# A change to a kernel

A Trainium2 kernel in raw Bass. Each change is traced through the code before it is run; then its result is given, and at the end why.

## The inputs

From the reference program:

~~~python
kernel_name = 'mk_gnn_preln_d1_gnn_r8_8e445e'
_drawn_inputs = setup_inputs
def setup_inputs(seed: int=0):
    np.random.seed(seed)
    _w = jnp.asarray
    def _rec_inputs():
        import jax
        import jax.numpy as jnp
        _gk = jax.random.key(seed)
        x = -0.000202 + 1 * jax.random.normal(jax.random.fold_in(_gk, 1), (12500, 64), jnp.float32)
        src = jax.random.randint(jax.random.fold_in(_gk, 2), (400000,), 0, 12500, jnp.int32)
        dst = jnp.minimum((12500 * jax.random.uniform(jax.random.fold_in(_gk, 3), (400000,)) ** 2.0).astype(jnp.int32), 99999)
        _o = jnp.argsort(dst, stable=True)
        src = src[_o]
        dst = dst[_o]
        edge_weight1 = -0.000414295 + 0.999828 * jax.random.normal(jax.random.fold_in(_gk, 12), (400000, 1), jnp.float32)
        return (x, src, dst, edge_weight1)
    x, src, dst, edge_weight1 = _rec_inputs()
    def _L0_gnn_setup():
        import jax, jax.numpy as jnp
        import numpy as np
        N_NODES = 12500
        N_EDGES = 200000
        IN_FEATS = 64
        OUT_FEATS = 64
        EDGE_FEATS = 1
        key = jax.random.key(seed)
        ks = jax.random.split(key, 6)
        h = jax.random.normal(ks[0], (N_NODES, IN_FEATS), dtype=jnp.float32)
        e = jax.random.normal(ks[1], (N_EDGES, EDGE_FEATS), dtype=jnp.float32)
        src = jax.random.randint(ks[2], (N_EDGES,), 0, N_NODES, dtype=jnp.int32)
        dst = jax.random.randint(ks[3], (N_EDGES,), 0, N_NODES, dtype=jnp.int32)
        cat_dim = 2 * IN_FEATS + EDGE_FEATS
        W1 = jax.random.normal(ks[4], (cat_dim, OUT_FEATS), dtype=jnp.float32) / np.sqrt(cat_dim)
        b1 = jnp.zeros((OUT_FEATS,), dtype=jnp.float32)
        W2 = jax.random.normal(ks[5], (OUT_FEATS, OUT_FEATS), dtype=jnp.float32) / np.sqrt(OUT_FEATS)
        b2 = jnp.zeros((OUT_FEATS,), dtype=jnp.float32)
        return {'h': h, 'e': e, 'src': src, 'dst': dst, 'W1': W1, 'b1': b1, 'W2': W2, 'b2': b2}
    _L0_gnn_all = _L0_gnn_setup()
    _L0_gnn_in = {k: v for k, v in _L0_gnn_all.items() if k in ('W1', 'b1', 'W2', 'b2')}
    del _L0_gnn_all
    return {'x': x, 'src': src, 'dst': dst, 'edge_weight1': edge_weight1, 'L0_gnn_W1': _L0_gnn_in['W1'], 'L0_gnn_b1': _L0_gnn_in['b1'], 'L0_gnn_W2': _L0_gnn_in['W2'], 'L0_gnn_b2': _L0_gnn_in['b2']}
def setup_inputs(seed=0):
    import zlib
    import numpy as np
    out = dict(_drawn_inputs(seed))
    spreads = {'L0_gnn_b1': (0.0, 0.1), 'L0_gnn_b2': (0.0, 0.1)}
    factors = {'edge_weight1': 4.986}
    for name, (base, spread) in spreads.items():
        noise = np.random.default_rng([zlib.crc32(name.encode()), seed]).standard_normal(out[name].shape)
        drawn = base * np.exp(spread * noise) if base else spread * noise
        out[name] = jnp.asarray(drawn.astype(out[name].dtype))
    for name, factor in factors.items():
        out[name] = (out[name] * factor).astype(out[name].dtype)
    return out
~~~

## The kernel

This version passes the check below. Parts that the changes do not touch are left out, as marked.

~~~python
import concourse.bass as bass
from concourse import mybir
from contextlib import ExitStack
def preln_gnn_layer(nc, x, src_cols, dst_cols, edge_cols, dst_flat, w1, b1, w2, b2, consts, out,
                    NODES, EDGES):
    fp32, bf16, i32 = mybir.dt.float32, mybir.dt.bfloat16, mybir.dt.int32
    ALU, ACT, AX = mybir.AluOpType, mybir.ActivationFunctionType, mybir.AxisListType
    ds = bass.ds
    P = 128
    F = 64
    TILES = EDGES // P
    WINDOWS = -(-NODES // P)
    TAIL = NODES - (WINDOWS - 1) * P
    EXTRA = WINDOWS - 1
    VISITS = TILES + EXTRA
    G = 6
    SLOTS = 3
    BATCHES = VISITS // G
    TURNS = BATCHES // SLOTS
    assert TILES * P == EDGES and BATCHES * G == VISITS and TURNS * SLOTS == BATCHES
    TILE_TURNS = TILES // (SLOTS * G)
    assert TILE_TURNS * SLOTS * G + G <= TILES and EXTRA < TILE_TURNS - 1
    COLS = VISITS + G
    GROUP = 8
    GROUPS = -(-WINDOWS // GROUP)
    EPS = 1e-5
    FAR = float(1 << 20)
    CHECK_P = 125
    CHECK_N = EDGES // CHECK_P
    assert CHECK_P * CHECK_N == EDGES and WINDOWS % 2 == 0
    SORT_SLOTS = 5
    SORT_TURNS = TILES // SORT_SLOTS
    assert SORT_SLOTS * SORT_TURNS == TILES
    def group_windows(g):
        return min(GROUP, WINDOWS - g * GROUP)
    a_table = nc.dram_tensor("a_table", (WINDOWS * P, F), fp32).ap()
    sorted_src = nc.dram_tensor("sorted_src", (EDGES, 1), i32).ap()
    sorted_dst = nc.dram_tensor("sorted_dst", (EDGES, 1), i32).ap()
    sorted_edge = nc.dram_tensor("sorted_edge", (EDGES, 1), fp32).ap()
    a_rows = a_table.rearrange("(w p) f -> p w f", p=P)
    with ExitStack() as ctx:
        def sb(name, shape, dt):
            return ctx.enter_context(nc.sbuf_tensor(name, shape, dt))
        def pb(name, shape, dt):
            return ctx.enter_context(nc.psum_tensor(name, shape, dt))
        def sem(name):
            return ctx.enter_context(nc.semaphore(name))
        cst = sb("cst", [P, 3 * P + 1], fp32)
        ident = cst[:, 0:P]
        iota = cst[:, P:2 * P]
        before = cst[:, 2 * P:3 * P]
        next_first = cst[:, 3 * P:3 * P + 1]
        ones = sb("ones", [P, P], fp32)
        ident_bf = sb("ident_bf", [P, P], bf16)
        eps_col = sb("eps_col", [P, 1], fp32)
        w1a = sb("w1a", [P, P], fp32)
        w1b = sb("w1b", [P, P], fp32)
        w2d = sb("w2d", [P, P], fp32)
        we_rows = sb("we_rows", [P, F], fp32)
        b1_rows = sb("b1_rows", [P, F], fp32)
        b2_rows = sb("b2_rows", [P, F], fp32)
        node_buf = sb("node_buf", [P, WINDOWS * (F + 1)], fp32)
        x_sb = node_buf[:, 0:WINDOWS * F].rearrange("p (w f) -> p w f", f=F)
        ends = sb("ends", [P, 2 * COLS], i32)
        dst_sb = ends[:, 0:COLS]
        src_sb = ends[:, COLS:2 * COLS]
        x_again = ends[:, 0:WINDOWS * F].bitcast(fp32).rearrange("p (w f) -> p w f", f=F)
        EARLY = COLS // (GROUP * F) * GROUP
        edge_sb = sb("edge_sb", [P, COLS], fp32)
        base_sb = sb("base_sb", [P, COLS], i32)
        rel_sb = base_sb[:, :].bitcast(fp32)
        win_row = sb("win_row", [1, G + COLS], i32)
        acc = [sb("acc", [P, WINDOWS, F + 1], fp32)[:, :, :], node_buf[:, :].rearrange("p (w f) -> p w f", f=F + 1)]
        b_table = sb("b_table", [P, WINDOWS, 3, F], bf16)
        stat = sb("stat", [P, 5, WINDOWS], fp32)
        viol = sb("viol", [P, 1], fp32)
# ... lines 77 to 83 left out
        loop_buf = sb("loop_buf", [P, 3, SLOTS * G * F], fp32)
        ew, pre, rest = (loop_buf[:, n, :].rearrange("p (s g f) -> p s g f", s=SLOTS, g=G) for n in range(3))
        a_stage = a_edge[:, :, :, :].rearrange("p s g f -> p (s g f)")[:, 0:2 * GROUP * F].rearrange("p (s n) -> p s n", s=2)
        square = loop_buf[:, 0, 0:2 * GROUP * F].rearrange("p (s n) -> p s n", s=2)
        b_rest = loop_buf[:, 1:3, :].rearrange("p a n -> p (a n)")[:, 0:3 * GROUP * F].rearrange("p (s n) -> p s n", s=3)
# ... lines 89 to 93 left out
        check_a = acc[0].rearrange("p w f -> p (w f)")[0:CHECK_P, 0:CHECK_N + 1].bitcast(i32)
        check_b = b_table[:, :, :, :].rearrange("p w s f -> p (w s f)").bitcast(fp32)[0:CHECK_P, 0:CHECK_N]
        h_t = x_sb[:, :, :].rearrange("p w f -> p (w f)").rearrange("p (k n) -> p k n", n=P)
        sums = b_table[:, :, :, :].rearrange("p w s f -> p (w s f)").bitcast(fp32)[:, 0:WINDOWS * F]
        less = b_table[:, :, :, :].rearrange("p w s f -> p (w s f)").bitcast(fp32)
        bank = [pb(f"bank{i}", [P, 512], fp32) for i in range(7)]
# ... lines 100 to 102 left out
        s_cst = sem("s_cst")
        s_setup = sem("s_setup")
        s_x = [sem(f"s_x{i}") for i in range(2)]
        s_x_again = sem("s_x_again")
        s_flat = sem("s_flat")
        s_src = sem("s_src")
        s_dst = sem("s_dst")
        s_edge = sem("s_edge")
        s_base = sem("s_base")
        s_viol = sem("s_viol")
        s_violsum = sem("s_violsum")
        s_flag = sem("s_flag")
        s_ln = sem("s_ln")
        s_sq = sem("s_sq")
        s_std = sem("s_std")
        s_h = sem("s_h")
        s_ht_ps = sem("s_ht_ps")
        s_ht = sem("s_ht")
        s_a_ps = sem("s_a_ps")
        s_a_sb = sem("s_a_sb")
        s_a_out = [sem(f"s_a_out{i}") for i in range(2)]
        s_b_ps = sem("s_b_ps")
        s_bfull = sem("s_bfull")
        s_bhi = sem("s_bhi")
        s_brest = sem("s_brest")
        s_bmid = sem("s_bmid")
        s_blo = sem("s_blo")
        s_prep = sem("s_prep")
# ... lines 131 to 133 left out
        s_tables = sem("s_tables")
# ... lines 135 to 149 left out
        s_acc = sem("s_acc")
# ... lines 151 to 197 left out
        def vector_sort(dve):
# ... lines 199 to 210 left out
            STEPS = 7
# ... lines 212 to 251 left out
        def load_windows(eng, regs, first):
            eng.reg_load(regs, win_row[0:1, ds(first, G)])
            return [eng.snap(r, min_val=0, max_val=WINDOWS - 1) for r in regs]
        def a_table_done(eng):
            for i in range(2):
                eng.wait_ge(s_a_out[i], 16 * len(range(i, GROUPS, 2)))
        block = ctx.enter_context(nc.Block())
        @block.sync
        def _(sp):
            sp.dma_start(cst[:, :], consts).then_inc(s_cst, 16)
            full = x[0:(WINDOWS - 1) * P, :].rearrange("(w p) f -> p w f", p=P)
            for g in range(GROUPS):
                n = group_windows(g)
                if g >= 2:
                    sp.wait_ge(s_x[g % 2], 16 * (g // 2))
                if g == GROUPS - 1:
                    sp.wait_ge(s_setup, 1)
                    if n > 1:
                        sp.dma_start(x_sb[:, g * GROUP:WINDOWS - 1, :], full[:, g * GROUP:WINDOWS - 1, :]).then_inc(s_x[g % 2], 16)
                    sp.dma_start(x_sb[0:TAIL, WINDOWS - 1, :], x[(WINDOWS - 1) * P:NODES, :]).then_inc(s_x[g % 2], 16)
                else:
                    sp.dma_start(x_sb[:, g * GROUP:g * GROUP + n, :], full[:, g * GROUP:g * GROUP + n, :]).then_inc(s_x[g % 2], 16)
            for g in range(GROUPS):
                n = group_windows(g)
                sp.wait_ge(s_a_sb, g + 1)
                sp.dma_start(a_rows[:, g * GROUP:g * GROUP + n, :],
                             a_stage[:, g % 2, 0:n * F].rearrange("p (w f) -> p w f", f=F)).then_inc(s_a_out[g % 2], 16)
            sp.wait_ge(s_tables, 1)
            def load_indices(turn, slot):
                sp.dma_start(idx[:, slot, :], src_sb[:, ds((turn * SLOTS + slot) * G, G)]).then_inc(s_idx[slot], 16)
            def load_turn(turn):
                for slot in range(SLOTS):
                    sp.wait_ge(s_gather[slot], turn * (16 * G))
                    load_indices(turn, slot)
            for slot in range(SLOTS):
# ... lines 287 to 306 left out
            for g in range(GROUPS):
# ... lines 308 to 314 left out
                if last:
                    sp.dma_start(out[(WINDOWS - 1) * P:NODES, :], x_again[0:TAIL, WINDOWS - 1, :]).then_inc(s_out, 16)
            sp.wait_ge(s_out, 16 * (GROUPS + 1))
        @block.scalar
        def _(act):
            act.wait_ge(s_setup, 1)
            for k in range(2):
                act.dma_start(w1a[k * F:(k + 1) * F, k * F:(k + 1) * F], w1[0:F, :]).then_inc(s_cst, 16)
                act.dma_start(w1b[k * F:(k + 1) * F, k * F:(k + 1) * F], w1[F:2 * F, :]).then_inc(s_cst, 16)
                act.dma_start(w2d[k * F:(k + 1) * F, k * F:(k + 1) * F], w2).then_inc(s_cst, 16)
            act.dma_start(we_rows[:, :], w1[2 * F:2 * F + 1, :].partition_broadcast(P) if False else w1[2 * F:2 * F + 1, :].to_broadcast([P, F])).then_inc(s_cst, 16)
            act.dma_start(b1_rows[:, :], b1.unsqueeze(0).to_broadcast([P, F])).then_inc(s_cst, 16)
            act.dma_start(b2_rows[:, :], b2.unsqueeze(0).to_broadcast([P, F])).then_inc(s_cst, 16)
            rows = dst_flat.rearrange("(p n) -> p n", p=CHECK_P)
            act.dma_start(check_a[:, 0:CHECK_N], rows).then_inc(s_flat, 16)
            with nc.allow_non_contiguous_dma("one value a row"):
                act.dma_start(check_a[0:CHECK_P - 1, CHECK_N:CHECK_N + 1], rows[1:CHECK_P, 0:1]).then_inc(s_flat, 16)
            act.dma_start(base_sb[:, 0:TILES], dst_cols[0:1, :].to_broadcast([P, TILES])).then_inc(s_base, 16)
            act.dma_start(dst_sb[:, 0:TILES], dst_cols).then_inc(s_dst, 16)
            act.dma_start(src_sb[:, 0:TILES], src_cols).then_inc(s_src, 16)
            act.dma_start(edge_sb[:, 0:TILES], edge_cols).then_inc(s_edge, 16)
            for g in range(GROUPS):
                n = group_windows(g)
                w = slice(g * GROUP, g * GROUP + n)
                act.wait_ge(s_ln, 3 * g + 2 if False else 5 * g + 3)
                if g >= 2:
                    act.wait_ge(s_ln, 5 * (g - 2) + 4)
                nc.scalar.activation(square[:, g % 2, 0:n * F], x_sb[:, w, :].rearrange("p w f -> p (w f)"), ACT.Square).then_inc(s_sq, 1)
                act.wait_ge(s_ln, 5 * g + 4)
                nc.scalar.activation(stat[:, 3, w], stat[:, 2, w], ACT.Sqrt, bias=eps_col[:, :], scale=1.0 / F).then_inc(s_std, 1)
            for g in range(GROUPS):
                n = group_windows(g)
                act.wait_ge(s_ht_ps, g + 1)
                nc.scalar.copy(h_t[:, g * 4:g * 4 + n // 2, :].rearrange("p k n -> p (k n)"), bank[g % 2][:, 0:n * F]).then_inc(s_ht, 1)
                act.wait_ge(s_a_ps, g + 1)
                if g >= 2:
                    act.wait_ge(s_a_out[g % 2], 16 * (g // 2))
                nc.scalar.copy(a_stage[:, g % 2, 0:n * F], bank[2 + g % 2][:, 0:n * F]).then_inc(s_a_sb, 1)
            for g in range(GROUPS):
                n = group_windows(g)
                w = slice(g * GROUP, g * GROUP + n)
                act.wait_ge(s_bfull, g + 1)
                nc.scalar.copy(b_table[:, w, 0, :], b_rest[:, 0, 0:n * F].rearrange("p (w f) -> p w f", f=F)).then_inc(s_bhi, 1)
                act.wait_ge(s_brest, g + 1)
                nc.scalar.copy(b_table[:, w, 1, :], b_rest[:, 1, 0:n * F].rearrange("p (w f) -> p w f", f=F)).then_inc(s_bmid, 1)
            def one_hot_out(batch, slot):
                act.wait_ge(s_t, batch + 1)
                nc.scalar.copy(onehot_t[:, slot, :, :], bank_t[slot]).then_inc(s_oht, 1)
            act.wait_ge(s_tables, 1)
            one_hot_out(0, 0)
            with act.Fori(0, TURNS) as turn:
                for slot in range(SLOTS):
                    batch = turn * SLOTS + slot
                    act.wait_ge(s_pre, batch + 1)
                    nc.scalar.activation(r_hi[:, slot, :, 0:F], pre[:, slot, :, :], ACT.Relu).then_inc(s_hi, 1)
                    act.wait_ge(s_rest, batch + 1)
                    nc.scalar.copy(r_mid[:, slot, :, :], rest[:, slot, :, :]).then_inc(s_mid, 1)
                    one_hot_out(batch + 1, (slot + 1) % SLOTS)
            for g in range(GROUPS):
                n = group_windows(g)
                act.wait_ge(s_ft_ps, g + 1)
                nc.scalar.copy(sums[:, g * GROUP * F:(g * GROUP + n) * F], bank[g % 2][:, 0:n * F]).then_inc(s_ft, 1)
        @block.gpsimd
        def _(pool):
            pool.wait_ge(s_flag, 1)
            unsorted = pool.value_load(flag[0:1, 0:1], min_val=0, max_val=1)
            with pool.If(unsorted):
                pool_sort(pool)
            a_table_done(pool)
            used = pool.alloc_register("used")
            pool.reg_mov(used, 1)
            def gather(turn, slot, first):
                pool.wait_ge(s_idx[slot], (turn + 1) * 16)
                if not first:
                    pool.wait_ge(s_u, used)
                    pool.reg_alu(used, used, 1, ALU.add)
                for v in range(G):
                    pool.indirect_dma_start(a_edge[:, slot, v, :], None, a_table,
                                            bass.IndirectOffsetOnAxis(idx[:, slot, v:v + 1], 0)).then_inc(s_gather[slot], 16)
            for slot in range(SLOTS):
                gather(0, slot, True)
            with pool.Fori(1, TURNS) as turn:
                for slot in range(SLOTS):
                    gather(turn, slot, False)
            pool.wait_ge(s_acc, G * (BATCHES + 1) + 2)
            for g in range(GROUPS):
                n = group_windows(g)
                w = slice(g * GROUP, g * GROUP + n)
                nc.gpsimd.tensor_tensor(sums[:, g * GROUP * F:(g * GROUP + n) * F].rearrange("p (w f) -> p w f", f=F), acc[0][:, w, 0:F], acc[1][:, w, 0:F], ALU.add).then_inc(s_sums, 1)
        @block.vector
        def _(dve):
            nc.vector.memset(w1a[:, :], 0.0)
            nc.vector.memset(w1b[:, :], 0.0)
            nc.vector.memset(w2d[:, :], 0.0)
            nc.vector.memset(x_sb[F:P, WINDOWS - 1, :], 0.0)
            nc.vector.memset(check_a[96:CHECK_P, CHECK_N:CHECK_N + 1], NODES)
            nc.vector.memset(eps_col[:, :], EPS)
            nc.vector.memset(ones[:, :], 1.0).then_inc(s_setup, 1)
            dve.wait_ge(s_cst, 16 * 10)
            nc.vector.tensor_copy(ident_bf[:, :], ident).then_inc(s_setup, 1)
            for g in range(GROUPS):
                n = group_windows(g)
                w = slice(g * GROUP, g * GROUP + n)
                many = [P, n, F]
                dve.wait_ge(s_x[g % 2], 16 * (g // 2 + 1) if g < GROUPS - 1 else 16 * (g // 2 + 1 + (n > 1)))
                nc.vector.tensor_reduce(stat[:, 0, w], x_sb[:, w, :], AX.X, ALU.add).then_inc(s_ln, 1)
                dve.wait_ge(s_ln, 5 * g + 1)
                nc.vector.tensor_scalar(stat[:, 1, w], stat[:, 0, w], 1.0 / F, None, ALU.mult).then_inc(s_ln, 1)
                dve.wait_ge(s_ln, 5 * g + 2)
                nc.vector.tensor_tensor(x_sb[:, w, :], x_sb[:, w, :], stat[:, 1, w].unsqueeze(2).to_broadcast(many), ALU.subtract).then_inc(s_ln, 1)
                dve.wait_ge(s_sq, g + 1)
                nc.vector.tensor_reduce(stat[:, 2, w], square[:, g % 2, 0:n * F].rearrange("p (w f) -> p w f", f=F), AX.X, ALU.add).then_inc(s_ln, 1)
                dve.wait_ge(s_std, g + 1)
                nc.vector.reciprocal(stat[:, 4, w], stat[:, 3, w]).then_inc(s_ln, 1)
                dve.wait_ge(s_ln, 5 * g + 5)
                nc.vector.scalar_tensor_tensor(x_sb[:, w, :], x_sb[:, w, :], 0.0, stat[:, 4, w].unsqueeze(2).to_broadcast(many),
                                               ALU.max, ALU.mult).then_inc(s_h, 1)
            dve.wait_ge(s_flat, 32)
            nc.vector.tensor_tensor(check_b, check_a[:, 0:CHECK_N], check_a[:, 1:CHECK_N + 1], ALU.is_gt).then_inc(s_viol, 1)
            nc.vector.memset(viol[:, :], 0.0).then_inc(s_viol, 1)
            dve.wait_ge(s_viol, 2)
            nc.vector.tensor_reduce(viol[0:CHECK_P, :], check_b, AX.X, ALU.max).then_inc(s_viol, 1)
            dve.wait_ge(s_violsum, 1)
            nc.vector.tensor_scalar(flag[0:1, 0:1], bank[4][0:1, 0:1], 1.0, None, ALU.min).then_inc(s_flag, 1)
            dve.wait_ge(s_base, 16)
            dve.wait_ge(s_dst, 16)
            dve.wait_ge(s_src, 16)
            dve.wait_ge(s_edge, 16)
            dve.wait_ge(s_flag, 1)
            unsorted = dve.value_load(flag[0:1, 0:1], min_val=0, max_val=1)
            with dve.If(unsorted):
                vector_sort(dve)
            nc.vector.memset(win_row[:, :], 0).then_inc(s_prep, 1)
            dve.wait_ge(s_prep, 1)
            nc.vector.tensor_scalar(win_row[0:1, G:G + TILES], base_sb[0:1, 0:TILES], 7, None, ALU.arith_shift_right).then_inc(s_prep, 1)
            nc.vector.tensor_copy(win_row[0:1, G + TILES:G + VISITS], iota[0:1, 1:WINDOWS]).then_inc(s_prep, 1)
            nc.vector.tensor_scalar(check_b[0:EXTRA, 0:TILES], base_sb[0:EXTRA, 0:TILES], next_first[0:EXTRA, :], 0.0,
                                    ALU.is_lt, ALU.add, accum_out=counts[0:EXTRA, :]).then_inc(s_prep, 1)
            dve.wait_ge(s_prep, 4)
            nc.vector.tensor_scalar(diag[0:EXTRA, :], ident[0:EXTRA, 0:EXTRA], counts[0:EXTRA, :], None, ALU.mult).then_inc(s_count, 1)
            nc.vector.tensor_scalar(base_sb[:, 0:TILES], base_sb[:, 0:TILES], -P, None, ALU.bitwise_and).then_inc(s_prep, 1)
            dve.wait_ge(s_prep, 5)
            nc.vector.tensor_tensor(rel_sb[:, 0:TILES], dst_sb[:, 0:TILES], base_sb[:, 0:TILES], ALU.subtract).then_inc(s_prep, 1)
            nc.vector.memset(rel_sb[:, VISITS:COLS], -1.0)
            nc.vector.memset(edge_sb[:, VISITS:COLS], 0.0)
            dve.wait_ge(s_count_ps, 1)
            tiles_before = bank[5][:, 0:EXTRA]
            nc.vector.tensor_scalar(extra_tile[0:1, :], bank[5][0:1, 0:EXTRA], -1.0, 0.0, ALU.add, ALU.max).then_inc(s_extra, 1)
            nc.vector.tensor_scalar(extra_base[:, :], tiles_before, 0.0, FAR, ALU.is_equal, ALU.mult).then_inc(s_prep, 1)
            dve.wait_ge(s_prep, 7)
            nc.vector.scalar_tensor_tensor(extra_base[:, :], iota[:, 1:WINDOWS], float(P), extra_base[:, :], ALU.mult, ALU.add).then_inc(s_prep, 1)
            for g in range(GROUPS):
                n = group_windows(g)
                w = slice(g * GROUP, g * GROUP + n)
                c = slice(0, n * F)
                dve.wait_ge(s_b_ps, g + 1)
                if g >= 1:
                    dve.wait_ge(s_bmid, g)
                nc.vector.tensor_tensor(b_rest[:, 0, c].rearrange("p (w f) -> p w f", f=F),
                                        bank[g % 2][:, c].rearrange("p (w f) -> p w f", f=F),
                                        b1_rows[:, :].unsqueeze(1).to_broadcast([P, n, F]), ALU.add).then_inc(s_bfull, 1)
                dve.wait_ge(s_bhi, g + 1)
                nc.vector.tensor_tensor(b_rest[:, 1, c].rearrange("p (w f) -> p w f", f=F),
                                        b_rest[:, 0, c].rearrange("p (w f) -> p w f", f=F), b_table[:, w, 0, :], ALU.subtract).then_inc(s_brest, 1)
                dve.wait_ge(s_bmid, g + 1)
                nc.vector.tensor_tensor(b_table[:, w, 2, :], b_rest[:, 1, c].rearrange("p (w f) -> p w f", f=F),
                                        b_table[:, w, 1, :], ALU.subtract).then_inc(s_blo, 1)
            nc.vector.memset(acc[0], 0.0).then_inc(s_acc, 1)
            nc.vector.memset(acc[1], 0.0).then_inc(s_acc, 1)
            nc.vector.memset(bank_seg, 0.0).then_inc(s_seg, 1)
            nc.vector.memset(r_hi[:, :, :, F:F + 1], 1.0).then_inc(s_tables, 1)
            window_regs = [dve.alloc_register(f"dve_window{v}") for v in range(G)]
            def one_hots(batch, slot):
                nc.vector.tensor_tensor(onehot[:, slot, :, :], rel_sb[:, ds(batch * G, G)].unsqueeze(2).to_broadcast([P, G, P]),
                                        iota.unsqueeze(1).to_broadcast([P, G, P]), ALU.is_equal).then_inc(s_oh, 1)
            def edge_terms(batch, slot):
                nc.vector.tensor_tensor(ew[:, slot, :, :], edge_sb[:, ds(batch * G, G)].unsqueeze(2).to_broadcast([P, G, F]),
                                        we_rows[:, :].unsqueeze(1).to_broadcast([P, G, F]), ALU.mult).then_inc(s_ew, 1)
# ... lines 493 to 530 left out
            for g in range(GROUPS):
# ... lines 532 to 543 left out
                dve.wait_ge(s_fx, 2 * g + 2)
                nc.vector.tensor_tensor(x_again[:, w, :], x_again[:, w, :], edge_bias, ALU.add).then_inc(s_fx, 1)
                dve.wait_ge(s_fx, 2 * g + 3)
                dve.wait_ge(s_f_ps, g + 1)
                nc.vector.tensor_tensor(x_again[:, w, :], x_again[:, w, :], bank[2 + g % 2][:, 0:n * F].rearrange("p (w f) -> p w f", f=F), ALU.add).then_inc(s_fin, 1)
        @block.tensor
        def _(pe):
            pe.wait_ge(s_setup, 2)
            for g in range(GROUPS):
                n = group_windows(g)
                pe.wait_ge(s_h, g + 1)
                if g >= 2:
                    pe.wait_ge(s_ht, g - 1)
                for k in range(n // 2):
                    w = g * GROUP + 2 * k
                    last = nc.tensor.transpose(bank[g % 2][:, k * P:(k + 1) * P], x_sb[:, w:w + 2, :].rearrange("p w f -> p (w f)"), ident)
                last.then_inc(s_ht_ps, 1)
                pe.wait_ge(s_ht, g + 1)
                if g >= 2:
                    pe.wait_ge(s_a_sb, g - 1)
                for k in range(n // 2):
                    last = nc.tensor.matmul(bank[2 + g % 2][:, k * P:(k + 1) * P], h_t[:, g * 4 + k, :], w1a[:, :], start=True, stop=True)
                last.then_inc(s_a_ps, 1)
            pe.wait_ge(s_viol, 3)
            nc.tensor.matmul(bank[4][:, 0:1], ones[:, :], viol[:, :], start=True, stop=True).then_inc(s_violsum, 1)
# ... lines 569 to 572 left out
            pe.wait_ge(s_count, 1)
            nc.tensor.matmul(bank[5][:, 0:EXTRA], ones[0:EXTRA, :], diag[0:EXTRA, :], start=True, stop=True).then_inc(s_count_ps, 1)
            for g in range(GROUPS):
                n = group_windows(g)
# ... lines 577 to 582 left out
            def transposes(batch, slot):
                pe.wait_ge(s_oh, batch + 1)
                for v in range(G):
                    last = nc.tensor.transpose(bank_t[slot][:, v, :], onehot[:, slot, v, :], ident_bf[:, :])
                last.then_inc(s_t, 1)
# ... lines 588 to 628 left out
def kernel(x, src, dst, edge_weight1, L0_gnn_W1, L0_gnn_b1, L0_gnn_W2, L0_gnn_b2):
# ... lines 630 to 633 left out
    P = 128
# ... lines 635 to 637 left out
    consts = np.concatenate([
        np.eye(P, dtype=np.float32),
        np.tile(np.arange(P, dtype=np.float32), (P, 1)),
# ... lines 641 to 650 left out
    args = [nc.dram_tensor(n, a.shape, mb.dt.from_np(a.dtype), kind="ExternalInput").ap() for n, a in arrays.items()]
    out = nc.dram_tensor("out", (nodes, feats), mb.dt.float32, kind="ExternalOutput").ap()
# ... lines 653 to 656 left out
~~~

## The check

Each version is built for the chip and then run in the instruction-level simulator with its race detector on. The run must end, and the outputs must be finite and agree with the reference within bounds. A version can fail by a data race, a semaphore race, a deadlock, NaN or inf, wrong values, a read of memory that it has not written, or a refusal by the build. The simulator fills memory that was never written with NaN and refuses most reads of bytes that still belong to an earlier tile.

## Change 1, to the kernel above

~~~diff
--- before.py
+++ after.py
@@ -28,6 +28,9 @@
     CHECK_P = 125
     CHECK_N = EDGES // CHECK_P
     assert CHECK_P * CHECK_N == EDGES and WINDOWS % 2 == 0
+    CHECK_PIECES = 5
+    PIECE = CHECK_N // CHECK_PIECES
+    assert PIECE * CHECK_PIECES == CHECK_N
     SORT_SLOTS = 5
     SORT_TURNS = TILES // SORT_SLOTS
     assert SORT_SLOTS * SORT_TURNS == TILES
@@ -73,7 +76,8 @@
         acc = [sb("acc", [P, WINDOWS, F + 1], fp32)[:, :, :], node_buf[:, :].rearrange("p (w f) -> p w f", f=F + 1)]
         b_table = sb("b_table", [P, WINDOWS, 3, F], bf16)
         stat = sb("stat", [P, 5, WINDOWS], fp32)
-        viol = sb("viol", [P, 1], fp32)
+        viol = sb("viol", [P, CHECK_PIECES + 2], fp32)
+        zero_col = sb("zero_col", [P, 1], fp32)
         flag = sb("flag", [1, 1], i32)
         counts = sb("counts", [P, 1], fp32)
         diag = sb("diag", [P, EXTRA], fp32)
@@ -85,7 +89,7 @@
         ew, pre, rest = (loop_buf[:, n, :].rearrange("p (s g f) -> p s g f", s=SLOTS, g=G) for n in range(3))
         a_stage = a_edge[:, :, :, :].rearrange("p s g f -> p (s g f)")[:, 0:2 * GROUP * F].rearrange("p (s n) -> p s n", s=2)
         square = loop_buf[:, 0, 0:2 * GROUP * F].rearrange("p (s n) -> p s n", s=2)
-        b_rest = loop_buf[:, 1:3, :].rearrange("p a n -> p (a n)")[:, 0:3 * GROUP * F].rearrange("p (s n) -> p s n", s=3)
+        b_rest = loop_buf[:, 1:3, :].rearrange("p a n -> p (a n)")[:, 0:4 * GROUP * F].rearrange("p (s n) -> p s n", s=4)
         onehot = sb("onehot", [P, SLOTS, G, P], bf16)
         onehot_t = sb("onehot_t", [P, SLOTS, G, P], bf16)
         r_hi = sb("r_hi", [P, SLOTS, G, F + 1], bf16)
@@ -93,6 +97,7 @@
         r_lo = sb("r_lo", [P, SLOTS, G, F], bf16)
         check_a = acc[0].rearrange("p w f -> p (w f)")[0:CHECK_P, 0:CHECK_N + 1].bitcast(i32)
         check_b = b_table[:, :, :, :].rearrange("p w s f -> p (w s f)").bitcast(fp32)[0:CHECK_P, 0:CHECK_N]
+        check_d = check_b.bitcast(i32)
         h_t = x_sb[:, :, :].rearrange("p w f -> p (w f)").rearrange("p (k n) -> p k n", n=P)
         sums = b_table[:, :, :, :].rearrange("p w s f -> p (w s f)").bitcast(fp32)[:, 0:WINDOWS * F]
         less = b_table[:, :, :, :].rearrange("p w s f -> p (w s f)").bitcast(fp32)
@@ -101,19 +106,27 @@
         bank_b = [bank[3 + s][:, 0:G * F].rearrange("p (g f) -> p g f", g=G) for s in range(3)]
         bank_seg = bank[6][:, 0:G * (F + 1)].rearrange("p (g f) -> p g f", g=G)
         s_cst = sem("s_cst")
+        s_w = sem("s_w")
+        s_zero = sem("s_zero")
         s_setup = sem("s_setup")
-        s_x = [sem(f"s_x{i}") for i in range(2)]
+        s_x = [sem(f"s_x{i}") for i in range(GROUPS)]
         s_x_again = sem("s_x_again")
         s_flat = sem("s_flat")
         s_src = sem("s_src")
         s_dst = sem("s_dst")
         s_edge = sem("s_edge")
         s_base = sem("s_base")
+        s_diff = sem("s_diff")
         s_viol = sem("s_viol")
+        s_ordered = sem("s_ordered")
         s_violsum = sem("s_violsum")
         s_flag = sem("s_flag")
-        s_ln = sem("s_ln")
+        s_sum = sem("s_sum")
+        s_mean = sem("s_mean")
+        s_xc = sem("s_xc")
         s_sq = sem("s_sq")
+        s_var = sem("s_var")
+        s_inv = sem("s_inv")
         s_std = sem("s_std")
         s_h = sem("s_h")
         s_ht_ps = sem("s_ht_ps")
@@ -262,21 +275,26 @@
             full = x[0:(WINDOWS - 1) * P, :].rearrange("(w p) f -> p w f", p=P)
             for g in range(GROUPS):
                 n = group_windows(g)
-                if g >= 2:
-                    sp.wait_ge(s_x[g % 2], 16 * (g // 2))
                 if g == GROUPS - 1:
                     sp.wait_ge(s_setup, 1)
-                    if n > 1:
-                        sp.dma_start(x_sb[:, g * GROUP:WINDOWS - 1, :], full[:, g * GROUP:WINDOWS - 1, :]).then_inc(s_x[g % 2], 16)
-                    sp.dma_start(x_sb[0:TAIL, WINDOWS - 1, :], x[(WINDOWS - 1) * P:NODES, :]).then_inc(s_x[g % 2], 16)
+                    sp.dma_start(x_sb[:, g * GROUP:WINDOWS - 1, :], full[:, g * GROUP:WINDOWS - 1, :]).then_inc(s_x[g], 16)
+                    sp.dma_start(x_sb[0:TAIL, WINDOWS - 1, :], x[(WINDOWS - 1) * P:NODES, :]).then_inc(s_x[g], 16)
                 else:
-                    sp.dma_start(x_sb[:, g * GROUP:g * GROUP + n, :], full[:, g * GROUP:g * GROUP + n, :]).then_inc(s_x[g % 2], 16)
+                    sp.dma_start(x_sb[:, g * GROUP:g * GROUP + n, :], full[:, g * GROUP:g * GROUP + n, :]).then_inc(s_x[g], 16)
+            rows = dst_flat.rearrange("(p n) -> p n", p=CHECK_P)
+            sp.dma_start(check_a[:, 0:CHECK_N], rows).then_inc(s_flat, 16)
+            with nc.allow_non_contiguous_dma("one value a row"):
+                sp.dma_start(check_a[0:CHECK_P - 1, CHECK_N:CHECK_N + 1], rows[1:CHECK_P, 0:1]).then_inc(s_flat, 16)
+            sp.dma_start(base_sb[:, 0:TILES], dst_cols[0:1, :].to_broadcast([P, TILES])).then_inc(s_base, 16)
+            sp.dma_start(src_sb[:, 0:TILES], src_cols).then_inc(s_src, 16)
+            sp.dma_start(dst_sb[:, 0:TILES], dst_cols).then_inc(s_dst, 16)
+            sp.dma_start(edge_sb[:, 0:TILES], edge_cols).then_inc(s_edge, 16)
             for g in range(GROUPS):
                 n = group_windows(g)
                 sp.wait_ge(s_a_sb, g + 1)
                 sp.dma_start(a_rows[:, g * GROUP:g * GROUP + n, :],
                              a_stage[:, g % 2, 0:n * F].rearrange("p (w f) -> p w f", f=F)).then_inc(s_a_out[g % 2], 16)
-            sp.wait_ge(s_tables, 1)
+            sp.wait_ge(s_ordered, 1)
             def load_indices(turn, slot):
                 sp.dma_start(idx[:, slot, :], src_sb[:, ds((turn * SLOTS + slot) * G, G)]).then_inc(s_idx[slot], 16)
             def load_turn(turn):
@@ -319,44 +337,48 @@
         def _(act):
             act.wait_ge(s_setup, 1)
             for k in range(2):
-                act.dma_start(w1a[k * F:(k + 1) * F, k * F:(k + 1) * F], w1[0:F, :]).then_inc(s_cst, 16)
-                act.dma_start(w1b[k * F:(k + 1) * F, k * F:(k + 1) * F], w1[F:2 * F, :]).then_inc(s_cst, 16)
-                act.dma_start(w2d[k * F:(k + 1) * F, k * F:(k + 1) * F], w2).then_inc(s_cst, 16)
-            act.dma_start(we_rows[:, :], w1[2 * F:2 * F + 1, :].partition_broadcast(P) if False else w1[2 * F:2 * F + 1, :].to_broadcast([P, F])).then_inc(s_cst, 16)
-            act.dma_start(b1_rows[:, :], b1.unsqueeze(0).to_broadcast([P, F])).then_inc(s_cst, 16)
-            act.dma_start(b2_rows[:, :], b2.unsqueeze(0).to_broadcast([P, F])).then_inc(s_cst, 16)
-            rows = dst_flat.rearrange("(p n) -> p n", p=CHECK_P)
-            act.dma_start(check_a[:, 0:CHECK_N], rows).then_inc(s_flat, 16)
-            with nc.allow_non_contiguous_dma("one value a row"):
-                act.dma_start(check_a[0:CHECK_P - 1, CHECK_N:CHECK_N + 1], rows[1:CHECK_P, 0:1]).then_inc(s_flat, 16)
-            act.dma_start(base_sb[:, 0:TILES], dst_cols[0:1, :].to_broadcast([P, TILES])).then_inc(s_base, 16)
-            act.dma_start(dst_sb[:, 0:TILES], dst_cols).then_inc(s_dst, 16)
-            act.dma_start(src_sb[:, 0:TILES], src_cols).then_inc(s_src, 16)
-            act.dma_start(edge_sb[:, 0:TILES], edge_cols).then_inc(s_edge, 16)
-            for g in range(GROUPS):
-                n = group_windows(g)
-                w = slice(g * GROUP, g * GROUP + n)
-                act.wait_ge(s_ln, 3 * g + 2 if False else 5 * g + 3)
-                if g >= 2:
-                    act.wait_ge(s_ln, 5 * (g - 2) + 4)
-                nc.scalar.activation(square[:, g % 2, 0:n * F], x_sb[:, w, :].rearrange("p w f -> p (w f)"), ACT.Square).then_inc(s_sq, 1)
-                act.wait_ge(s_ln, 5 * g + 4)
-                nc.scalar.activation(stat[:, 3, w], stat[:, 2, w], ACT.Sqrt, bias=eps_col[:, :], scale=1.0 / F).then_inc(s_std, 1)
-            for g in range(GROUPS):
-                n = group_windows(g)
-                act.wait_ge(s_ht_ps, g + 1)
-                nc.scalar.copy(h_t[:, g * 4:g * 4 + n // 2, :].rearrange("p k n -> p (k n)"), bank[g % 2][:, 0:n * F]).then_inc(s_ht, 1)
-                act.wait_ge(s_a_ps, g + 1)
-                if g >= 2:
-                    act.wait_ge(s_a_out[g % 2], 16 * (g // 2))
-                nc.scalar.copy(a_stage[:, g % 2, 0:n * F], bank[2 + g % 2][:, 0:n * F]).then_inc(s_a_sb, 1)
-            for g in range(GROUPS):
-                n = group_windows(g)
-                w = slice(g * GROUP, g * GROUP + n)
-                act.wait_ge(s_bfull, g + 1)
-                nc.scalar.copy(b_table[:, w, 0, :], b_rest[:, 0, 0:n * F].rearrange("p (w f) -> p w f", f=F)).then_inc(s_bhi, 1)
-                act.wait_ge(s_brest, g + 1)
-                nc.scalar.copy(b_table[:, w, 1, :], b_rest[:, 1, 0:n * F].rearrange("p (w f) -> p w f", f=F)).then_inc(s_bmid, 1)
+                act.dma_start(w1a[k * F:(k + 1) * F, k * F:(k + 1) * F], w1[0:F, :]).then_inc(s_w, 16)
+                act.dma_start(w1b[k * F:(k + 1) * F, k * F:(k + 1) * F], w1[F:2 * F, :]).then_inc(s_w, 16)
+                act.dma_start(w2d[k * F:(k + 1) * F, k * F:(k + 1) * F], w2).then_inc(s_w, 16)
+            act.dma_start(we_rows[:, :], w1[2 * F:2 * F + 1, :].to_broadcast([P, F])).then_inc(s_w, 16)
+            act.dma_start(b1_rows[:, :], b1.unsqueeze(0).to_broadcast([P, F])).then_inc(s_w, 16)
+            act.dma_start(b2_rows[:, :], b2.unsqueeze(0).to_broadcast([P, F])).then_inc(s_w, 16)
+            for step in range(GROUPS + 4):
+                if step < GROUPS:
+                    g, n = step, group_windows(step)
+                    act.wait_ge(s_xc, g + 1)
+                    if g >= 2:
+                        act.wait_ge(s_var, g - 1)
+                    nc.scalar.activation(square[:, g % 2, 0:n * F], x_sb[:, g * GROUP:g * GROUP + n, :].rearrange("p w f -> p (w f)"),
+                                         ACT.Square).then_inc(s_sq, 1)
+                if 1 <= step <= GROUPS:
+                    g, n = step - 1, group_windows(step - 1)
+                    w = slice(g * GROUP, g * GROUP + n)
+                    act.wait_ge(s_var, g + 1)
+                    nc.scalar.activation(stat[:, 3, w], stat[:, 2, w], ACT.Sqrt, bias=eps_col[:, :], scale=1.0 / F).then_inc(s_std, 1)
+                if 3 <= step < GROUPS + 3:
+                    g, n = step - 3, group_windows(step - 3)
+                    act.wait_ge(s_ht_ps, g + 1)
+                    nc.scalar.copy(h_t[:, g * 4:g * 4 + n // 2, :].rearrange("p k n -> p (k n)"), bank[g % 2][:, 0:n * F]).then_inc(s_ht, 1)
+                if 4 <= step:
+                    g, n = step - 4, group_windows(step - 4)
+                    act.wait_ge(s_a_ps, g + 1)
+                    if g >= 2:
+                        act.wait_ge(s_a_out[g % 2], 16 * (g // 2))
+                    nc.scalar.copy(a_stage[:, g % 2, 0:n * F], bank[2 + g % 2][:, 0:n * F]).then_inc(s_a_sb, 1)
+            for step in range(GROUPS + 1):
+                if step < GROUPS:
+                    g, n = step, group_windows(step)
+                    act.wait_ge(s_bfull, g + 1)
+                    nc.scalar.copy(b_table[:, g * GROUP:g * GROUP + n, 0, :], b_rest[:, g % 2, 0:n * F].rearrange("p (w f) -> p w f", f=F)).then_inc(s_bhi, 1)
+                    cells = slice(g * GROUP * F, (g + 1) * GROUP * F if g < GROUPS - 1 else WINDOWS * (F + 1))
+                    size = cells.stop - cells.start
+                    last = nc.scalar.copy(node_buf[:, cells], zero_col[:, :].to_broadcast([P, size]))
+                if step >= 1:
+                    g, n = step - 1, group_windows(step - 1)
+                    act.wait_ge(s_brest, g + 1)
+                    nc.scalar.copy(b_table[:, g * GROUP:g * GROUP + n, 1, :], b_rest[:, 2 + g % 2, 0:n * F].rearrange("p (w f) -> p w f", f=F)).then_inc(s_bmid, 1)
+            last.then_inc(s_acc, 1)
             def one_hot_out(batch, slot):
                 act.wait_ge(s_t, batch + 1)
                 nc.scalar.copy(onehot_t[:, slot, :, :], bank_t[slot]).then_inc(s_oht, 1)
@@ -376,6 +398,31 @@
                 nc.scalar.copy(sums[:, g * GROUP * F:(g * GROUP + n) * F], bank[g % 2][:, 0:n * F]).then_inc(s_ft, 1)
         @block.gpsimd
         def _(pool):
+            nc.gpsimd.memset(x_sb[F:P, WINDOWS - 1, :], 0.0).then_inc(s_zero, 1)
+            pool.wait_ge(s_zero, 1)
+            nc.gpsimd.memset(check_a[96:CHECK_P, CHECK_N:CHECK_N + 1], NODES).then_inc(s_zero, 1)
+            pool.wait_ge(s_zero, 2)
+            nc.gpsimd.memset(w1a[:, :], 0.0)
+            nc.gpsimd.memset(w1b[:, :], 0.0)
+            nc.gpsimd.memset(w2d[:, :], 0.0)
+            nc.gpsimd.memset(eps_col[:, :], EPS)
+            nc.gpsimd.memset(zero_col[:, :], 0.0)
+            nc.gpsimd.memset(viol[:, :], 0.0)
+            nc.gpsimd.memset(ones[:, :], 1.0).then_inc(s_setup, 1)
+            pool.wait_ge(s_cst, 16)
+            nc.gpsimd.tensor_copy(ident_bf[:, :], ident).then_inc(s_setup, 1)
+            for g in range(GROUPS):
+                n = group_windows(g)
+                w = slice(g * GROUP, g * GROUP + n)
+                pool.wait_ge(s_mean, g + 1)
+                nc.gpsimd.tensor_tensor(x_sb[:, w, :], x_sb[:, w, :], stat[:, 1, w].unsqueeze(2).to_broadcast([P, n, F]), ALU.subtract).then_inc(s_xc, 1)
+                k = g - (GROUPS - CHECK_PIECES)
+                if k >= 0:
+                    c = slice(k * PIECE, (k + 1) * PIECE)
+                    pool.wait_ge(s_flat, 32)
+                    nc.gpsimd.tensor_tensor(check_d[:, c], check_a[:, k * PIECE + 1:(k + 1) * PIECE + 1], check_a[:, c], ALU.subtract).then_inc(s_diff, 1)
+            pool.wait_ge(s_diff, CHECK_PIECES)
+            nc.gpsimd.memset(acc[0], 0.0).then_inc(s_acc, 1)
             pool.wait_ge(s_flag, 1)
             unsorted = pool.value_load(flag[0:1, 0:1], min_val=0, max_val=1)
             with pool.If(unsorted):
@@ -403,37 +450,32 @@
                 nc.gpsimd.tensor_tensor(sums[:, g * GROUP * F:(g * GROUP + n) * F].rearrange("p (w f) -> p w f", f=F), acc[0][:, w, 0:F], acc[1][:, w, 0:F], ALU.add).then_inc(s_sums, 1)
         @block.vector
         def _(dve):
-            nc.vector.memset(w1a[:, :], 0.0)
-            nc.vector.memset(w1b[:, :], 0.0)
-            nc.vector.memset(w2d[:, :], 0.0)
-            nc.vector.memset(x_sb[F:P, WINDOWS - 1, :], 0.0)
-            nc.vector.memset(check_a[96:CHECK_P, CHECK_N:CHECK_N + 1], NODES)
-            nc.vector.memset(eps_col[:, :], EPS)
-            nc.vector.memset(ones[:, :], 1.0).then_inc(s_setup, 1)
-            dve.wait_ge(s_cst, 16 * 10)
-            nc.vector.tensor_copy(ident_bf[:, :], ident).then_inc(s_setup, 1)
-            for g in range(GROUPS):
-                n = group_windows(g)
-                w = slice(g * GROUP, g * GROUP + n)
-                many = [P, n, F]
-                dve.wait_ge(s_x[g % 2], 16 * (g // 2 + 1) if g < GROUPS - 1 else 16 * (g // 2 + 1 + (n > 1)))
-                nc.vector.tensor_reduce(stat[:, 0, w], x_sb[:, w, :], AX.X, ALU.add).then_inc(s_ln, 1)
-                dve.wait_ge(s_ln, 5 * g + 1)
-                nc.vector.tensor_scalar(stat[:, 1, w], stat[:, 0, w], 1.0 / F, None, ALU.mult).then_inc(s_ln, 1)
-                dve.wait_ge(s_ln, 5 * g + 2)
-                nc.vector.tensor_tensor(x_sb[:, w, :], x_sb[:, w, :], stat[:, 1, w].unsqueeze(2).to_broadcast(many), ALU.subtract).then_inc(s_ln, 1)
-                dve.wait_ge(s_sq, g + 1)
-                nc.vector.tensor_reduce(stat[:, 2, w], square[:, g % 2, 0:n * F].rearrange("p (w f) -> p w f", f=F), AX.X, ALU.add).then_inc(s_ln, 1)
-                dve.wait_ge(s_std, g + 1)
-                nc.vector.reciprocal(stat[:, 4, w], stat[:, 3, w]).then_inc(s_ln, 1)
-                dve.wait_ge(s_ln, 5 * g + 5)
-                nc.vector.scalar_tensor_tensor(x_sb[:, w, :], x_sb[:, w, :], 0.0, stat[:, 4, w].unsqueeze(2).to_broadcast(many),
-                                               ALU.max, ALU.mult).then_inc(s_h, 1)
-            dve.wait_ge(s_flat, 32)
-            nc.vector.tensor_tensor(check_b, check_a[:, 0:CHECK_N], check_a[:, 1:CHECK_N + 1], ALU.is_gt).then_inc(s_viol, 1)
-            nc.vector.memset(viol[:, :], 0.0).then_inc(s_viol, 1)
-            dve.wait_ge(s_viol, 2)
-            nc.vector.tensor_reduce(viol[0:CHECK_P, :], check_b, AX.X, ALU.max).then_inc(s_viol, 1)
+            for step in range(GROUPS + 2):
+                if step < GROUPS:
+                    g, n = step, group_windows(step)
+                    w = slice(g * GROUP, g * GROUP + n)
+                    dve.wait_ge(s_x[g], 16 if g < GROUPS - 1 else 32)
+                    nc.vector.tensor_reduce(stat[:, 0, w], x_sb[:, w, :], AX.X, ALU.add).then_inc(s_sum, 1)
+                    dve.wait_ge(s_sum, g + 1)
+                    nc.vector.tensor_scalar(stat[:, 1, w], stat[:, 0, w], 1.0 / F, None, ALU.mult).then_inc(s_mean, 1)
+                if 1 <= step <= GROUPS:
+                    g, n = step - 1, group_windows(step - 1)
+                    w = slice(g * GROUP, g * GROUP + n)
+                    dve.wait_ge(s_sq, g + 1)
+                    nc.vector.tensor_reduce(stat[:, 2, w], square[:, g % 2, 0:n * F].rearrange("p (w f) -> p w f", f=F), AX.X, ALU.add).then_inc(s_var, 1)
+                if step >= 2:
+                    g, n = step - 2, group_windows(step - 2)
+                    w = slice(g * GROUP, g * GROUP + n)
+                    dve.wait_ge(s_std, g + 1)
+                    nc.vector.reciprocal(stat[:, 4, w], stat[:, 3, w]).then_inc(s_inv, 1)
+                    dve.wait_ge(s_inv, g + 1)
+                    nc.vector.scalar_tensor_tensor(x_sb[:, w, :], x_sb[:, w, :], 0.0, stat[:, 4, w].unsqueeze(2).to_broadcast([P, n, F]),
+                                                   ALU.max, ALU.mult).then_inc(s_h, 1)
+            dve.wait_ge(s_diff, CHECK_PIECES)
+            dve.wait_ge(s_setup, 2)
+            nc.vector.tensor_reduce(viol[0:CHECK_P, 1:2], check_d, AX.X, ALU.min).then_inc(s_viol, 1)
+            dve.wait_ge(s_viol, 1)
+            nc.vector.tensor_scalar(viol[0:CHECK_P, 0:1], viol[0:CHECK_P, 1:2], 0.0, None, ALU.is_lt).then_inc(s_viol, 1)
             dve.wait_ge(s_violsum, 1)
             nc.vector.tensor_scalar(flag[0:1, 0:1], bank[4][0:1, 0:1], 1.0, None, ALU.min).then_inc(s_flag, 1)
             dve.wait_ge(s_base, 16)
@@ -444,16 +486,16 @@
             unsorted = dve.value_load(flag[0:1, 0:1], min_val=0, max_val=1)
             with dve.If(unsorted):
                 vector_sort(dve)
-            nc.vector.memset(win_row[:, :], 0).then_inc(s_prep, 1)
-            dve.wait_ge(s_prep, 1)
-            nc.vector.tensor_scalar(win_row[0:1, G:G + TILES], base_sb[0:1, 0:TILES], 7, None, ALU.arith_shift_right).then_inc(s_prep, 1)
+            nc.vector.memset(win_row[:, 0:G], 0)
+            nc.vector.memset(win_row[:, G + VISITS:G + COLS], 0).then_inc(s_prep, 1)
+            nc.vector.tensor_scalar(win_row[0:1, G:G + TILES], base_sb[0:1, 0:TILES], 7, None, ALU.arith_shift_right).then_inc(s_ordered, 1)
             nc.vector.tensor_copy(win_row[0:1, G + TILES:G + VISITS], iota[0:1, 1:WINDOWS]).then_inc(s_prep, 1)
             nc.vector.tensor_scalar(check_b[0:EXTRA, 0:TILES], base_sb[0:EXTRA, 0:TILES], next_first[0:EXTRA, :], 0.0,
                                     ALU.is_lt, ALU.add, accum_out=counts[0:EXTRA, :]).then_inc(s_prep, 1)
-            dve.wait_ge(s_prep, 4)
+            dve.wait_ge(s_prep, 3)
             nc.vector.tensor_scalar(diag[0:EXTRA, :], ident[0:EXTRA, 0:EXTRA], counts[0:EXTRA, :], None, ALU.mult).then_inc(s_count, 1)
             nc.vector.tensor_scalar(base_sb[:, 0:TILES], base_sb[:, 0:TILES], -P, None, ALU.bitwise_and).then_inc(s_prep, 1)
-            dve.wait_ge(s_prep, 5)
+            dve.wait_ge(s_prep, 4)
             nc.vector.tensor_tensor(rel_sb[:, 0:TILES], dst_sb[:, 0:TILES], base_sb[:, 0:TILES], ALU.subtract).then_inc(s_prep, 1)
             nc.vector.memset(rel_sb[:, VISITS:COLS], -1.0)
             nc.vector.memset(edge_sb[:, VISITS:COLS], 0.0)
@@ -461,26 +503,33 @@
             tiles_before = bank[5][:, 0:EXTRA]
             nc.vector.tensor_scalar(extra_tile[0:1, :], bank[5][0:1, 0:EXTRA], -1.0, 0.0, ALU.add, ALU.max).then_inc(s_extra, 1)
             nc.vector.tensor_scalar(extra_base[:, :], tiles_before, 0.0, FAR, ALU.is_equal, ALU.mult).then_inc(s_prep, 1)
-            dve.wait_ge(s_prep, 7)
+            dve.wait_ge(s_prep, 6)
             nc.vector.scalar_tensor_tensor(extra_base[:, :], iota[:, 1:WINDOWS], float(P), extra_base[:, :], ALU.mult, ALU.add).then_inc(s_prep, 1)
-            for g in range(GROUPS):
-                n = group_windows(g)
-                w = slice(g * GROUP, g * GROUP + n)
-                c = slice(0, n * F)
-                dve.wait_ge(s_b_ps, g + 1)
-                if g >= 1:
-                    dve.wait_ge(s_bmid, g)
-                nc.vector.tensor_tensor(b_rest[:, 0, c].rearrange("p (w f) -> p w f", f=F),
-                                        bank[g % 2][:, c].rearrange("p (w f) -> p w f", f=F),
-                                        b1_rows[:, :].unsqueeze(1).to_broadcast([P, n, F]), ALU.add).then_inc(s_bfull, 1)
-                dve.wait_ge(s_bhi, g + 1)
-                nc.vector.tensor_tensor(b_rest[:, 1, c].rearrange("p (w f) -> p w f", f=F),
-                                        b_rest[:, 0, c].rearrange("p (w f) -> p w f", f=F), b_table[:, w, 0, :], ALU.subtract).then_inc(s_brest, 1)
-                dve.wait_ge(s_bmid, g + 1)
-                nc.vector.tensor_tensor(b_table[:, w, 2, :], b_rest[:, 1, c].rearrange("p (w f) -> p w f", f=F),
-                                        b_table[:, w, 1, :], ALU.subtract).then_inc(s_blo, 1)
-            nc.vector.memset(acc[0], 0.0).then_inc(s_acc, 1)
-            nc.vector.memset(acc[1], 0.0).then_inc(s_acc, 1)
+            for step in range(GROUPS + 2):
+                if step < GROUPS:
+                    g, n = step, group_windows(step)
+                    c = slice(0, n * F)
+                    dve.wait_ge(s_b_ps, g + 1)
+                    if g >= 2:
+                        dve.wait_ge(s_brest, g - 1)
+                    nc.vector.tensor_tensor(b_rest[:, g % 2, c].rearrange("p (w f) -> p w f", f=F),
+                                            bank[g % 2][:, c].rearrange("p (w f) -> p w f", f=F),
+                                            b1_rows[:, :].unsqueeze(1).to_broadcast([P, n, F]), ALU.add).then_inc(s_bfull, 1)
+                if 1 <= step <= GROUPS:
+                    g, n = step - 1, group_windows(step - 1)
+                    c, w = slice(0, n * F), slice(g * GROUP, g * GROUP + n)
+                    dve.wait_ge(s_bhi, g + 1)
+                    if g >= 2:
+                        dve.wait_ge(s_blo, g - 1)
+                    nc.vector.tensor_tensor(b_rest[:, 2 + g % 2, c].rearrange("p (w f) -> p w f", f=F),
+                                            b_rest[:, g % 2, c].rearrange("p (w f) -> p w f", f=F), b_table[:, w, 0, :], ALU.subtract).then_inc(s_brest, 1)
+                if step >= 2:
+                    g, n = step - 2, group_windows(step - 2)
+                    c, w = slice(0, n * F), slice(g * GROUP, g * GROUP + n)
+                    dve.wait_ge(s_bmid, g + 1)
+                    nc.vector.tensor_tensor(b_table[:, w, 2, :], b_rest[:, 2 + g % 2, c].rearrange("p (w f) -> p w f", f=F),
+                                            b_table[:, w, 1, :], ALU.subtract).then_inc(s_blo, 1)
+            dve.wait_ge(s_acc, 2)
             nc.vector.memset(bank_seg, 0.0).then_inc(s_seg, 1)
             nc.vector.memset(r_hi[:, :, :, F:F + 1], 1.0).then_inc(s_tables, 1)
             window_regs = [dve.alloc_register(f"dve_window{v}") for v in range(G)]
@@ -549,23 +598,27 @@
         @block.tensor
         def _(pe):
             pe.wait_ge(s_setup, 2)
-            for g in range(GROUPS):
-                n = group_windows(g)
-                pe.wait_ge(s_h, g + 1)
-                if g >= 2:
-                    pe.wait_ge(s_ht, g - 1)
-                for k in range(n // 2):
-                    w = g * GROUP + 2 * k
-                    last = nc.tensor.transpose(bank[g % 2][:, k * P:(k + 1) * P], x_sb[:, w:w + 2, :].rearrange("p w f -> p (w f)"), ident)
-                last.then_inc(s_ht_ps, 1)
-                pe.wait_ge(s_ht, g + 1)
-                if g >= 2:
-                    pe.wait_ge(s_a_sb, g - 1)
-                for k in range(n // 2):
-                    last = nc.tensor.matmul(bank[2 + g % 2][:, k * P:(k + 1) * P], h_t[:, g * 4 + k, :], w1a[:, :], start=True, stop=True)
-                last.then_inc(s_a_ps, 1)
-            pe.wait_ge(s_viol, 3)
-            nc.tensor.matmul(bank[4][:, 0:1], ones[:, :], viol[:, :], start=True, stop=True).then_inc(s_violsum, 1)
+            pe.wait_ge(s_w, 16 * 9)
+            for step in range(GROUPS + 1):
+                if step < GROUPS:
+                    g, n = step, group_windows(step)
+                    pe.wait_ge(s_h, g + 1)
+                    if g >= 2:
+                        pe.wait_ge(s_ht, g - 1)
+                    for k in range(n // 2):
+                        w = g * GROUP + 2 * k
+                        last = nc.tensor.transpose(bank[g % 2][:, k * P:(k + 1) * P], x_sb[:, w:w + 2, :].rearrange("p w f -> p (w f)"), ident)
+                    last.then_inc(s_ht_ps, 1)
+                if step >= 1:
+                    g, n = step - 1, group_windows(step - 1)
+                    pe.wait_ge(s_ht, g + 1)
+                    if g >= 2:
+                        pe.wait_ge(s_a_sb, g - 1)
+                    for k in range(n // 2):
+                        last = nc.tensor.matmul(bank[2 + g % 2][:, k * P:(k + 1) * P], h_t[:, g * 4 + k, :], w1a[:, :], start=True, stop=True)
+                    last.then_inc(s_a_ps, 1)
+            pe.wait_ge(s_viol, 2)
+            nc.tensor.matmul(bank[4][:, 0:1], ones[:, :], viol[:, 0:1], start=True, stop=True).then_inc(s_violsum, 1)
             pe.wait_ge(s_flag, 1)
             unsorted = pe.value_load(flag[0:1, 0:1], min_val=0, max_val=1)
             with pe.If(unsorted):
~~~

### Trace

1. Hunks in order.
 - CHECK_PIECES, PIECE added. `viol` widened to 7 columns, `zero_col` added. `b_rest` gets 4 slots, and `check_d` is an int32 view of `check_b`.
 - Semaphores: s_w, s_zero, s_diff, s_ordered added; s_ln split into s_sum, s_mean, s_xc, s_var, s_inv; s_x is one per group.
 - SP: x loads lose their waits, the index loads move here from ACT, and `wait_ge(s_tables, 1)` becomes `wait_ge(s_ordered, 1)`.
 - ACT: weights count on s_w; the norm and table loops are skewed; ACT zeroes `node_buf`.
 - Pool: setup memsets, ident_bf, mean subtraction, order differences, acc[0] zeroing.
 - DVE: skewed norm, new order test, s_prep renumbered, skewed b_table loop, wait on s_acc.
 - PE: s_w wait, skewed transposes and matmuls, s_viol 2, `viol[:, 0:1]`.

2. Constants: 400000 edges give TILES 3125; 12500 nodes give WINDOWS 98, TAIL 84, EXTRA 97; VISITS 3222, COLS 3228, GROUPS 13 with a last n of 2. CHECK_N is 3200 and PIECE 640, so the assert holds. `b_rest` takes 4*512=2048 of 2*1152=2304 floats. SBUF growth is tens of bytes.

3. Setup on Pool. Does a DMA overtake a memset? SP waits s_setup 1 before the tail x load and so before the later `check_a` loads; ACT waits it before the weights. The increment sits on the last memset, `ones`. The Trainium skill says a Pool instruction completes only when all eight cores have signalled, and each core takes its instructions in turn, so the earlier memsets have ended. Rows 64..83 of window 97 and rows 96..123 of column 3200 are zeroed or filled first and loaded second. Row 124 keeps NODES.

4. Constants' readers. DVE lost `s_cst` 160. Its uses of cst follow `wait_ge(s_setup, 2)`, which Pool raises after `s_cst` 16. PE waits s_setup 2 and s_w 144, and nine DMAs give exactly 144. b1_rows is read by DVE after s_b_ps, which PE raises after s_w. ACT reads eps_col and zero_col after s_setup 1. All covered.

5. Norm pipeline. Group 0: s_x[0] 16, sum, s_sum 1, mean, s_mean 1, Pool subtract, s_xc 1, ACT square, s_sq 1, DVE var at step 1, s_var 1, ACT sqrt at step 1, DVE inverse at step 2, s_h 1. Group 2's square reuses slot 0 and waits s_var 1, the reduction of group 0. Group 12 waits s_x[12] at 32 for its two DMAs. The in-place scale of x_sb follows s_std g+1, behind Pool's write and ACT's read of that group. A mean on DVE waits its sum, and the inverse waits s_inv before use.

6. Is there a cycle among DVE, ACT, Pool and PE? ACT step 4 runs square 4, sqrt 3, ht copy 1, a copy 0. Square 4 needs mean 4 from DVE step 4; sqrt 3 needs var 3 from the same step, which needs square 3 from ACT step 3. Copy ht 1 needs transpose group 1, needing s_h 2 from DVE step 3. Copy a 0 needs matmul 0, queued after transpose 1 and needing ht 1 from ACT step 3. Matmul 2 needs s_a_sb 1, already raised. At the end, ACT step 16 copies a 12; DVE has finished at step 14 and PE's last step is 12+1. A copy for g≥2 waits s_a_out, served by SP, whose preceding DMAs need only s_setup. No cycle.
 PSUM: transpose g waits s_ht g-1 on bank g%2; matmul g waits s_a_sb g-1 on bank 2+g%2. h_t group g is the same bytes as x_sb group g, written after s_ht_ps g+1.

7. Order check. Pool's groups 8 to 12 take pieces 0 to 4 after s_flat 32; the last reads columns 2560..3200, inside the 3201 of `check_a`. Differences of ids below 12501 are exact in fp32. The s_flat wait cannot cycle, since SP issues those loads before waiting on s_a_sb. DVE reduces 125 rows to `viol[.,1]`, waits s_viol 1, and writes column 0; rows 125..127 remain zero from the memset. PE waits 2, both increments. A negative minimum gives 1, so the flag keeps its meaning. Sorted input leaves it 0, and the sort is skipped. Whether the left out vector_sort or pool_sort uses acc[0] as scratch is not shown; that branch is not taken with this dst.

8. acc clearing. Pool zeroes acc[0] after its five differences, the only readers of check_a. ACT zeroes node_buf group g after s_bfull g+1, hence after s_b_ps g+1, when PE has read h_t group g. Cells are 512 g to 512(g+1), and for g=12 6144..6370, covering all. `last` is the group 12 zero copy; its increment completes behind the earlier copies, the Trainium skill calling ScalarE strict FIFO. DVE waits s_acc 2, which needs both engines since DVE adds its own only later. Pool's final target still includes 2.

9. b_table loop. bfull 2 reuses slot 0 after s_brest 1, which followed s_bhi 1. brest 2 reuses slot 2 after s_blo 1, which followed s_bmid 1. ACT runs bhi 0, bhi 1, bmid 0; DVE runs bfull 0, bfull 1, brest 0, bfull 2, brest 1, blo 0. Each DVE wait on ACT looks back one step; the last, blo 12, needs s_bmid 13 from ACT step 13. PE's bank reuse wait is left out (lines 577 to 582).

10. s_prep. New increments: second memset 1, copy 2, count 3, and 4, rel 5, extra_base 6, final 7. Waits 3, 4, 6 match. The shift now raises s_ordered; does base_sb's in-place mask overtake it? s_prep 3 comes from the count behind it, and the Trainium skill calls VectorE's queue strict FIFO. win_row is covered by 0..5, 6..3130, 3131..3227 and 3228..3233.

11. SP's earlier start. s_ordered follows DVE's waits on s_src, s_dst, s_edge and any sort, so src_sb columns 0..3124 are valid for the first idx loads. Gathers follow a_table_done, which protects a_stage inside a_edge. Extra columns depend on extra_tile, which raises s_extra; the code placing them (lines 287 to 306) is left out, and so is the early x_again load. From the second trip on, gathers wait s_u.

12. Legality: Pool operands are all in SBUF, partition starts 0, 64 and 96; ACT's broadcast copy is fp32; the reduction writes fp32 with a minimum, no narrow accumulation.

13. Nothing printed fails. The riskiest new access is SP starting on s_ordered; the printed idx reads are closed by `dve.wait_ge(s_src, 16)` ahead of that increment, with a remainder in unseen lines. Next is ACT's zeroing of node_buf, closed by `act.wait_ge(s_bfull, g + 1)`. The forecast is a pass.

Verdict before the run: it passes the check (chance of passing: 80 in 100).

### Result

The version passed the check.

## Why change 1 passed

A near version failed with a data race:

~~~text
RaceCondition: Single-core race (core 0)
READ(acc) without proper synchronization with prior op WRITE(acc) which is Pool instruction #34, but this READ is only synchronized with Pool instructions through #33.
Prior Instruction I-598 :  PL Memset wait:S[s_diff]>=5 out=[dt.float32@acc_set:[[6370, 128], [1, 6370]]] mode=Const constant=0  update:S[s_acc]++1
Current Instruction I-1600 : DVE TensorTensor out=[dt.float32@acc_set:R[DVE_tmp_1605][[6370, 128], [1, 65]]] in=[dt.float32@acc_set:R[DVE_tmp_1605][[6370, 128], [1, 65]], dt.float32@bank6_set:[[512, 128], [1, 65]]] op=AluOpType.add  update:S[s_acc]++1
~~~

From that version to this one:

~~~diff
--- before.py
+++ after.py
@@ -530,4 +530,5 @@
                     nc.vector.tensor_tensor(b_table[:, w, 2, :], b_rest[:, 2 + g % 2, c].rearrange("p (w f) -> p w f", f=F),
                                             b_table[:, w, 1, :], ALU.subtract).then_inc(s_blo, 1)
+            dve.wait_ge(s_acc, 2)
             nc.vector.memset(bank_seg, 0.0).then_inc(s_seg, 1)
             nc.vector.memset(r_hi[:, :, :, F:F + 1], 1.0).then_inc(s_tables, 1)
~~~

The easiest place to break is the clearing of `acc`, which moved off the engine that accumulates. In the original kernel DVE cleared both halves itself with `nc.vector.memset(acc[0], 0.0)` and the like for `acc[1]`. Now Pool runs `nc.gpsimd.memset(acc[0], 0.0).then_inc(s_acc, 1)` after `pool.wait_ge(s_diff, CHECK_PIECES)`, and ACT clears `node_buf`, which is `acc[1]`.

DVE's own `dve.wait_ge(s_diff, CHECK_PIECES)` covers Pool's work only through the subtractions. The memset follows them, so DVE needs a second wait. `dve.wait_ge(s_acc, 2)` supplies it: one increment comes from Pool and one from ACT's `last`.

The near version differs only in lacking that line. Its message names the pair: I-598, the Pool memset that waits for s_diff 5, and I-1600, a DVE add on 65 columns of `acc`. DVE is ordered with Pool through #33, likely the last subtraction, while the memset is #34.

The deciding rule comes from the message and a skill page: engines run independently, and an access on one is ordered behind another's only through a semaphore that follows the earlier access.

On a chip. No chip run of this version is shown, and a pass in the simulator leaves that open.

The trace in hindsight. The forecast was right. Step 8 decided it: it names Pool's zeroing of `acc[0]` and closes it with s_acc 2, one increment from each of Pool and ACT. Step 13 ranks other accesses higher, yet the closing line was already found.

The recount agrees: 6370 columns per half, s_w 144, s_prep waits 3, 4 and 6, `win_row` full to 3233, b_rest 2048 of 2304.

Steps 7, 8, 9 and 11 lean on left-out lines: the sort branch, the PE reads of h_t, bank reuse and the extra tiles. For this sorted input the pass settles the last three in the simulator; the sort branch was not run.

To carry over. When clearing an accumulator moves to another engine, check that the accumulating engine waits for an increment that proves the clear complete, such as one on the clear itself or on a later compute instruction of the clearing engine, since a wait on that engine's earlier work does not cover it.
